# A change to a kernel

A Trainium2 kernel in raw Bass. Each change is traced through the code before it is run; then its result is given, and at the end why.

## The inputs

From the reference program:

~~~python
kernel_name = 'mk_xattn_ffn_d2_seqx_r4_f7cc3b'
~~~

The reference program's inputs, by name, type and shape:

~~~text
x: float32 [4, 512, 256]
ctx_1024: float32 [4, 512, 256]
mask_1x1xSxS_fk0: float32 [1, 1, 512, 512]
mask_Bx1x1xS_ff1: float32 [4, 1, 1, 512]
L0_xattn_wq1: float32 [256, 256]
L0_xattn_bq1: float32 [256]
L0_xattn_wk1: float32 [256, 256]
L0_xattn_bk1: float32 [256]
L0_xattn_wv1: float32 [256, 256]
L0_xattn_bv1: float32 [256]
L0_xattn_wo1: float32 [256, 256]
L0_xattn_bo1: float32 [256]
L0_xattn_wq2: float32 [256, 256]
L0_xattn_bq2: float32 [256]
L0_xattn_wk2: float32 [256, 256]
L0_xattn_bk2: float32 [256]
L0_xattn_wv2: float32 [256, 256]
L0_xattn_bv2: float32 [256]
L0_xattn_wo2: float32 [256, 256]
L0_xattn_bo2: float32 [256]
L0_xattn_w_ff1: float32 [256, 1024]
L0_xattn_b_ff1: float32 [1024]
L0_xattn_w_ff2: float32 [1024, 256]
L0_xattn_b_ff2: float32 [256]
L0_xattn_g1: float32 [256]
L0_xattn_be1: float32 [256]
L0_xattn_g2: float32 [256]
L0_xattn_be2: float32 [256]
L0_xattn_g3: float32 [256]
L0_xattn_be3: float32 [256]
L0_ffn_weight_q: int8 [256, 256]
L0_ffn_weight_scale: float32 [256]
L0_ffn_bias: float32 [256]
L1_xattn_wq_w: float32 [256, 256]
L1_xattn_wq_b: float32 [256]
L1_xattn_wk_w: float32 [256, 256]
L1_xattn_wk_b: float32 [256]
L1_xattn_wv_w: float32 [256, 256]
L1_xattn_wv_b: float32 [256]
L1_xattn_dense_w: float32 [256, 256]
L1_xattn_dense_b: float32 [256]
L1_ffn_router_w: float32 [16, 256]
L1_ffn_gate_up_w: float32 [16, 256, 512]
L1_ffn_down_w: float32 [16, 256, 256]
L1_ffn_shared_gate_w: float32 [512, 256]
L1_ffn_shared_up_w: float32 [512, 256]
L1_ffn_shared_down_w: float32 [256, 512]
~~~

## The kernel

This version passes the check below. Parts that the changes do not touch are left out, as marked.

~~~python
import itertools
from contextlib import ExitStack
import concourse.bass as bass
from concourse import mybir
ALU = mybir.AluOpType
ACT = mybir.ActivationFunctionType
AX = mybir.AxisListType
F32 = mybir.dt.float32
BF16 = mybir.dt.bfloat16
I8 = mybir.dt.int8
I32 = mybir.dt.int32
U32 = mybir.dt.uint32
B, S, D, H = 4, 512, 256, 16
DEPTH = D // H
P = 128
QT = S // P
# ... lines 17 to 19 left out
NE, EH = 16, 256
SH = 512
# ... lines 22 to 36 left out
HT = SH // P
TOPK = 2
TILES = 2 * B * S // P + NE - 1
# ... lines 40 to 301 left out
def build(nc, x, ctxT, am, amT, pmrow, pmcol, wqkv, wo, bqk, brow, bff1, wff1, wff2, wi8,
# ... lines 303 to 320 left out
    with ExitStack() as phase:
# ... lines 322 to 346 left out
        before = sb("before", [P, P], BF16)
        R = [acc[:, p * QT:(p + 1) * QT, :] for p in range(B)]
# ... lines 349 to 358 left out
        hid = [ff_h[:, HT * p:HT * (p + 1), :] for p in range(EARLY_SHARED)]
# ... lines 360 to 447 left out
        EARLY, LATE = 2 * 16, 4 * 16
# ... lines 449 to 453 left out
        with nc.Block() as block:
# ... lines 455 to 588 left out
            def _(pool):
# ... lines 590 to 637 left out
                def norm(p, t):
                    pool.wait_ge(hn_ready[p], 4)
                    if (p, t) == (0, 0):
                        pool.wait_ge(late_in, LATE)
# ... lines 642 to 669 left out
                def affine(p, i, half):
                    if (p, i) == (0, 1):
                        pool.wait_ge(late_in, LATE)
                    pool.wait_ge(hn_ready[p], i + 1)
                    rows = R[p][:, 2 * half:2 * half + 2, :]
                    for op, row_of in ((ALU.mult, GAIN), (ALU.add, BETA)):
                        ins = pool.tensor_tensor(rows, rows, b_row[:, row_of + i - 1, :].unsqueeze(1)
# ... lines 677 to 681 left out
                def residual(p, i, half):
# ... lines 683 to 689 left out
                    rows = R[p][:, 2 * half:2 * half + 2, :]
                    ins = pool.tensor_tensor(rows, rows, b_row[:, row_of, :].unsqueeze(1)
# ... lines 692 to 722 left out
            def _(act):
# ... lines 724 to 772 left out
                for kind, *at in ORDER:
# ... lines 774 to 798 left out
                    elif kind == "swish":
                        p, m = at
                        i = p * HT + m
                        if i >= 2:
                            read_done(act, ("up", (i - 2) // HT, (i - 2) % HT))
# ... lines 804 to 810 left out
            def _(pe):
# ... lines 812 to 925 left out
                for kind, *at in ORDER:
# ... lines 927 to 943 left out
                    elif kind == "col":
                        n, what, m, kd = at
                        if n == B:
                            pe.wait_ge(late_in, LATE)
# ... lines 948 to 952 left out
                    elif kind == "out":
                        n, half, i = at
                        if n == 0 and half == 0:
                            pe.wait_ge(late_in, LATE)
# ... lines 957 to 972 left out
                    elif kind == "down":
                        read_done(pe, ("up", p, HT - 1))
                        tokens(("down", *at[0:2]), at[1], hid[p], s_dn, HT, (at[2],))
# ... lines 976 to 1004 left out
            def _(dve):
# ... lines 1006 to 1016 left out
                def statistics(p, i, half):
# ... lines 1018 to 1020 left out
                    if i == 4:
                        dve.wait_ge(norm_ready, QT * p + 2 * half + 2)
                        dve.wait_ge(again_in[p], 16)
                        rows = slice(2 * half, 2 * half + 2)
                        link(dve.tensor_tensor(R[p][:, rows, :], R[p][:, rows, :], T[p][:, rows, :], ALU.add))
# ... lines 1026 to 1134 left out
                def hidden(p, m):
                    i = p * HT + m
# ... lines 1137 to 1139 left out
                for kind, *at in ORDER:
# ... lines 1141 to 1169 left out
                        add("out", n, R[p], (R if a == 2 else T)[p], at[1])
                    elif kind == "ffadd":
                        dve.wait_ge(res_ready[p], RES[2])
                        add("ff2", p, R[p], T[p], at[1])
                    elif kind == "hid":
                        hidden(*at)
                    elif kind == "sadd":
                        dve.wait_ge(hn_ready[p], NORMS)
                        add("down", p, R[p], R[p], at[1])
                    elif kind == "i8turned":
                        m = bank_of(("i8T", p))
                        left(dve.tensor_copy(xqT[p].rearrange("p k s -> p (k s)"), m[:, :].bitcast(BF16)),
                             ("i8T", p))
                    elif kind == "i8add":
                        half = at[1]
                        m = bank_of(("i8", p, half))
                        for i in range(2):
                            t = 2 * half + i
                            ins = dve.scalar_tensor_tensor(out=T[p][:, t, :], in0=m[:, i * D:(i + 1) * D],
                                                           scalar=xscale[p][:, t:t + 1], in1=b_row[:, I8S, :],
                                                           op0=ALU.mult, op1=ALU.mult)
                        left(ins, ("i8", p, half))
                        read_done(dve, ("i8", p, half))
                        dve.wait_ge(res_ready[p], RES[4])
                        rows = slice(2 * half, 2 * half + 2)
                        link(dve.tensor_tensor(R[p][:, rows, :], T[p][:, rows, :], R[p][:, rows, :], ALU.add))
                    elif kind == "top":
                        m = bank_of(("logits", p))
                        left(dve.tensor_copy(lg[:, :, :].rearrange("p t e -> p (t e)"), m[:, 0:QT * NE]),
                             ("logits", p))
                        read_done(dve, ("logits", p))
                        if p:
                            dve.wait_ge(gate_sem[p - 1], 1)
                        else:
                            dve.wait_ge(consts_pool, 9)
                        for t in range(QT):
                            ins = dve.max(top[:, t, :], lg[:, t, :])
                        ins.then_inc(top_ready[p], 1)
                        dve.wait_ge(top_ready[p], 1)
                        for t in range(QT):
                            ins = dve.max_index(topi[:, t, :], top[:, t, :], lg[:, t, :])
                        link(ins)
                        link(dve.tensor_copy(route[p][:, :, 0:2], topi[:, :, 0:2]))
                        for t in range(QT):
                            for k in range(2):
                                ins = dve.tensor_scalar(sel[p % 2][:, k, t, :], iota_e[:, :], route[p][:, t, k:k + 1],
                                                        None, ALU.is_equal)
                        link(ins)
                        dve.tensor_tensor(both[p % 2][:, :, :], sel[p % 2][:, 0, :, :], sel[p % 2][:, 1, :, :],
                                          ALU.add).then_inc(both_ready[p], 1)
                    elif kind == "route":
                        dve.wait_ge(gate_sem[p], 1)
                        link(dve.tensor_scalar(gate_e[p][:, :, :], gate_e[p][:, :, :], 1.0, None, ALU.add))
                        dve.reciprocal(tags[:, p * QT:(p + 1) * QT, :, 1], gate_e[p][:, :, :])
                        m = bank_of(("rank", p))[:, 0:(QT + 1) * NE].rearrange("p (t e) -> p t e", e=NE)
                        link(dve.tensor_tensor(ranks[:, :, :], m[:, 0:QT, :],
                                               cnt[:, :].unsqueeze(1).broadcast_to([P, QT, NE]), ALU.add))
                        ins = dve.tensor_tensor(cnt[:, :], m[:, QT, :], cnt[:, :], ALU.add)
                        left(ins, ("rank", p))
                        read_done(dve, ("rank", p))
                        link(dve.tensor_tensor(sel[p % 2][:, :, :, :], sel[p % 2][:, :, :, :],
                                               ranks[:, :, :].unsqueeze(1).broadcast_to([P, 2, QT, NE]), ALU.mult))
                        link(dve.tensor_reduce(route[p][:, :, 2:4].rearrange("p t k -> p k t"), sel[p % 2][:, :, :, :],
                                               AX.X, ALU.add))
                        link(dve.scalar_tensor_tensor(out=slotf[:, :, :], in0=route[p][:, :, 0:2], scalar=float(SLOTS),
                                                      in1=route[p][:, :, 2:4], op0=ALU.mult, op1=ALU.add))
                        if p == 0:
                            dve.wait_ge(consts_pool, 11)
                        dve.tensor_copy(slot[:, p * QT:(p + 1) * QT, :], slotf[:, :, :]).then_inc(route_ready[p], 1)
    experts(nc, cnt, identf, acc, tags, slot, hT_last, s_gu, s_dn, swish, tagged, t_scr, tag_scr,
            gate_up, down, out)
def experts(nc, cnt, identf, acc, tags, slot, hT_last, s_gu, s_dn, sg, tagged, t_scr, tag_scr,
            gate_up, down, out):
    with ExitStack() as phase:
        def sb(name, shape, dt):
            return phase.enter_context(nc.sbuf_tensor(name, shape, dt))
        def sem(name):
            return phase.enter_context(nc.semaphore(name))
        NX = 33
        ROWS_SEM = 8
# ... lines 1250 to 1255 stand in the diff
        hid = sb("hid2", [P, 2, HT, S], F32)
        w_now = hid[:, 1, :, :].rearrange("p (i k) n -> p i k n", i=2)
        iota_t = sb("iota_t", [1, TILES], F32)
        iota_p = sb("iota_p", [P, 1], F32)
        ones_e = sb("ones_e", [P, NE], F32)
        ntile = sb("ntile", [P, NE], F32)
        end = sb("end", [P, NE], F32)
        past = sb("past", [1, TILES, NE], F32)
        texp = sb("texp", [1, TILES], F32)
        gone = sb("gone", [P, NE], F32)
        gone_tiles = sb("gone_tiles", [P, NE], F32)
        which = sb("which", [P, 1], F32)
        before_it = sb("before_it", [P, 1], F32)
        table_row = sb("table_row", [P, 1], U32)
        table = sb("table", [TILES, P, 2], F32)
        tag = sb("tag", [P, TILES], F32)
        gate = sb("gate", [P, TILES], F32)
        first_of = sb("first_of", [1, TILES], F32)
        landed = sb("landed", [1, TILES + 2], F32)
        landings = sb("landings", [1, TILES], I32)
        home = sb("home", [P, TILES], U32)
        token = sb("token", [P, TILES], U32)
        xr = sb("xr", [P, NX, D], F32)
        spare = [h.rearrange("p k (a n) -> p (k a) n", n=D) for h in hT_last[0:2]]
        spare.append(s_gu.rearrange("p i k (a n) -> p (i k a) n", n=D))
        homes = [xr[:, i, :] for i in range(NX)] + [h[:, i, :] for h in spare for i in range(h.shape[1])]
        homes_free = NX * [0] + 4 * [HT] + 4 * [2 * HT] + 8 * [3 * HT]
        xT = sb("xT", [P, 3, KD, P], F32)
        sgt = sb("sgt", [P, 2, EH], F32)
        ht = sb("ht", [P, 2, EH // P, P], F32)
        yt = sb("yt", [P, NY, D], F32)
        bank = [phase.enter_context(nc.psum_tensor(f"ebank{i}", [P, 512], F32)) for i in range(8)]
        w_in = sem("w_in")
        consts = sem("consts")
        row_ready = sem("row_ready")
        table_in = sem("table_in")
        table_turned = sem("table_turned")
        token_ready = sem("token_ready")
        up_full = sem("up_full")
        sg_done = sem("sg_done")
        hid_done = sem("hid_done")
        y_full = sem("y_full")
        y_read = sem("y_read")
        chain2 = sem("chain2")
        xr_in = [sem(f"xr_in{i}") for i in range(ROWS_SEM)]
        xT_full = sem("xT_full")
        xT_read = sem("xT_read")
        gu_full = sem("gu_full")
        staged = sem("staged")
        sg_ready = sem("sg_ready")
        h_ready = sem("h_ready")
        yt_full = sem("yt_full")
        yt_read = sem("yt_read")
        sum_out = [sem(f"sum_out{i}") for i in range(NY)]
        rows_out = sem("rows_out")
        landings_ready = sem("landings_ready")
        apart = sem("apart")
        tokens_of = t_scr.rearrange("b s n -> (b s) n")
        table_of = tag_scr.rearrange("(r q) c -> r (q c)", q=P)
        sums = out.rearrange("b s n -> (b s) n")
        def rows_landed(s):
            if s < NY:
                return sum_out[s], 16
            return xr_in[(s - NY) % ROWS_SEM], 16 * ((s - NY) // ROWS_SEM + 1)
        with nc.Block() as block:
            @block.sync
            def _(sp):
                sp.wait_ge(table_in, 16)
                for n in range(NE):
                    sp.dma_start(w_gu[:, n, :, :], gate_up[n].rearrange("(k p) n -> p k n", p=P)).then_inc(w_in, 16)
                    sp.dma_start(w_dn[:, n, :, :], down[n].rearrange("(k p) n -> p k n", p=P)).then_inc(w_in, 16)
                o = out.rearrange("b (t p) n -> b p t n", p=P)
                for b in range(B):
                    if b >= EARLY_SHARED:
                        sp.wait_ge(y_read, (b - EARLY_SHARED + 1) * QT)
                    sp.dma_start(o[b], acc[:, b * QT:(b + 1) * QT, :]).then_inc(rows_out, 16)
                sp.wait_ge(landings_ready, 1)
                for s in range(1, TILES):
                    sp.wait_ge(sum_out[(s - 1) % NY],
                               sp.value_load(landings[0:1, s:s + 1], min_val=16, max_val=8 * TILES))
                    sp.sem_inc(apart, 1)
                for i in range(NY):
                    sp.wait_ge(sum_out[i], 16 + 16 * ((TILES + NY - 1 - i) // NY))
            @block.gpsimd
            def _(pool):
                pool.iota(iota_t[:, :], [[1, TILES]], base=0, channel_multiplier=0,
                          allow_small_or_imprecise_dtypes=True).then_inc(consts, 1)
                pool.iota(iota_p[:, :], [[0, 1]], base=0, channel_multiplier=1,
                          allow_small_or_imprecise_dtypes=True).then_inc(consts, 1)
                pool.memset(table[:, :, :], NOWHERE).then_inc(consts, 1)
                pool.iota(landed[0:1, 1:TILES + 2], [[16, (TILES + 1) // NY], [0, NY]], base=16, channel_multiplier=0,
                          allow_small_or_imprecise_dtypes=True).then_inc(consts, 1)
                pool.wait_ge(consts, 4)
                pool.wait_ge(row_ready, 1)
                pool.wait_ge(tagged, 32 * TT)
                pool.indirect_dma_start(table[:, :, :].rearrange("s p c -> s (p c)"), None, table_of,
                                        bass.IndirectOffsetOnAxis(table_row[0:TILES, 0:1], 0),
                                        bounds_check=NE * SLOTS // P - 1, oob_is_err=False).then_inc(table_in, 16)
                pool.wait_ge(token_ready, 1)
                def rows(s):
                    landed_on, count = rows_landed(s)
                    if count > 16:
                        pool.wait_ge(landed_on, count - 16)
                    if homes_free[s]:
# ... lines 1360 to 1366 stand in the diff
                    if s:
                        pool.wait_ge(apart, s)
                    pool.wait_ge(yt_read, s + 1)
# ... lines 1370 to 1375 stand in the diff
                    act.wait_ge(up_full, n + 1)
                    if n >= 2:
                        act.wait_ge(hid_done, n - 1)
                    act.activation(sg[:, n % 2, :], bank[(n % 2) * 2][:, :], ACT.Silu).then_inc(sg_done, 1)
                def stage(s):
                    e = act.value_load(tile_expert[0:1, s:s + 1], min_val=0, max_val=NE - 1)
                    act.activation(w_now[:, s % 2, :, :].rearrange("p k n -> p (k n)"),
                                   w_gu[:, bass.ds(e, 1), :, :].rearrange("p a k n -> p (a k n)"),
                                   ACT.Identity).then_inc(staged, 1)
                act.wait_ge(w_in, 32 * NE)
                act.wait_ge(y_full, (LATE - 1) * QT)
                stage(0)
                stage(1)
                for s in range(TILES + 1):
                    if s < TILES:
                        act.wait_ge(gu_full, s + 1)
                        if s >= 2:
                            act.wait_ge(h_ready, s - 1)
                        act.activation(sgt[:, s % 2, :], bank[2 + s % 2][:, 0:EH], ACT.Silu).then_inc(sg_ready, 1)
                    if s + 2 < TILES:
                        stage(s + 2)
                    if s >= 1:
                        n = s - 1
                        act.wait_ge(yt_full, n + 1)
                        if n >= NY:
                            act.wait_ge(sum_out[n % NY], 16 + 16 * (n // NY))
                        act.activation(yt[:, n % NY, :], bank[4 + n % 4][:, 0:D], ACT.Identity,
                                       scale=gate[:, n:n + 1]).then_inc(yt_read, 1)
            @block.tensor
            def _(pe):
                def down_products(c):
                    pe.wait_ge(hid_done, HT * (c + 1))
                    for t in range(QT):
                        n = c * QT + t
                        if n >= 4:
                            pe.wait_ge(y_read, n - 3)
                        if n == QT - 1:
                            pe.wait_ge(token_ready, 1)
                        for k in range(HT):
                            ins = pe.matmul(bank[4 + n % 4][:, 0:D], hid[:, c % 2, k, t * P:(t + 1) * P],
                                            s_dn[:, k, :], start=(k == 0), stop=(k == HT - 1))
                        ins.then_inc(y_full, 1)
                def turn_table():
                    pe.wait_ge(table_in, 16)
                    for i in range(2):
                        ins = pe.transpose(bank[7][:, i * TILES:(i + 1) * TILES], table[:, :, i],
                                           identf[0:TILES, 0:TILES])
                    ins.then_inc(table_turned, 1)
                for c in range(LATE):
                    for m in range(HT):
                        n = c * HT + m
                        if n >= 2:
                            pe.wait_ge(hid_done, n - 1)
                        for i in range(2):
                            for k in range(KD):
                                ins = pe.matmul(bank[(n % 2) * 2 + i][:, :], s_gu[:, i, k, m * P:(m + 1) * P],
                                                hT_last[c][:, k, :], start=(k == 0), stop=(k == KD - 1))
                        ins.then_inc(up_full, 1)
                        if c and m == 0:
                            down_products(c - 1)
                        if (c, m) == TURNED_AT:
                            turn_table()
                def turn_rows(s):
                    pe.wait_ge(*rows_landed(s))
                    if s >= 2:
                        pe.wait_ge(xT_read, s - 1)
                    for k in range(KD):
                        ins = pe.transpose(bank[s % 2][:, k * P:(k + 1) * P], homes[s][:, k * P:(k + 1) * P],
                                           identf[:, :])
                    ins.then_inc(xT_full, 1)
                def gate_up_product(s):
                    pe.wait_ge(xT_read, s + 1)
                    pe.wait_ge(staged, s + 1)
                    if s >= 2:
                        pe.wait_ge(h_ready, s - 1)
                    for m in range(2 * EH // P):
                        for k in range(KD):
                            ins = pe.matmul(bank[2 + s % 2][:, m * P:(m + 1) * P],
                                            w_now[:, s % 2, k, m * P:(m + 1) * P],
                                            xT[:, s % 3, k, :], start=(k == 0), stop=(k == KD - 1))
# ... lines 1456 to 1465 left out
                pe.wait_ge(hid_done, LATE * HT - 1)
                turn_rows(0)
                turn_rows(1)
                down_products(LATE - 1)
                pe.wait_ge(w_in, 32 * NE)
                expert = []
                for s in range(TILES + 1):
                    if s < TILES:
                        expert.append(pe.value_load(tile_expert[0:1, s:s + 1], min_val=0, max_val=NE - 1))
                        gate_up_product(s)
                    if s + 2 < TILES:
                        turn_rows(s + 2)
                    if s == 1:
                        pe.wait_ge(y_read, LATE * QT)
# ... lines 1480 to 1482 left out
            def _(dve):
# ... lines 1484 to 1502 left out
                def tile_experts():
                    link(dve.tensor_tensor(past[:, :, :], iota_t[0:1, :].unsqueeze(2).broadcast_to([1, TILES, NE]),
                                           end[0:1, :].unsqueeze(1).broadcast_to([1, TILES, NE]), ALU.is_ge))
# ... lines 1506 to 1509 left out
                    link(dve.tensor_tensor(first_of[:, 1:TILES], texp[:, 1:TILES], texp[:, 0:TILES - 1], ALU.not_equal))
                    link(dve.scalar_tensor_tensor(out=first_of[:, 1:TILES], in0=first_of[:, 1:TILES], scalar=16.0,
                                                  in1=landed[:, 1:TILES], op0=ALU.mult, op1=ALU.add))
                    dve.tensor_copy(landings[:, 1:TILES], first_of[:, 1:TILES]).then_inc(landings_ready, 1)
                def addresses():
                    dve.wait_ge(table_turned, 1)
                    dve.tensor_copy(gate[:, :], bank[7][:, TILES:2 * TILES])
                    link(dve.tensor_copy(tag[:, :], bank[7][:, 0:TILES]))
                    dve.tensor_copy(home[:, :], tag[:, :])
                    dve.tensor_scalar(token[:, :], tag[:, :], SLOTS - 1.0, None, ALU.min).then_inc(token_ready, 1)
                def add_shared(c):
                    for t in range(QT):
# ... lines 1522 to 1524 left out
                        dve.tensor_tensor(acc[:, r, :], bank[4 + n % 4][:, 0:D], acc[:, r, :], ALU.add)\
                            .then_inc(y_read, 1)
                places()
                for c in range(LATE):
                    for m in range(HT):
                        n = c * HT + m
                        dve.wait_ge(sg_done, n + 1)
# ... lines 1532 to 1547 left out
                add_shared(LATE - 1)
                for s in range(TILES):
# ... lines 1550 to 1554 left out
                    if s + 2 < TILES:
# ... lines 1556 to 1590 left out
~~~

## The check

Each version is built for the chip and then run in the instruction-level simulator with its race detector on. The run must end, and the outputs must be finite and agree with the reference within bounds. A version can fail by a data race, a semaphore race, a deadlock, NaN or inf, wrong values, a read of memory that it has not written, or a refusal by the build. The simulator fills memory that was never written with NaN and refuses most reads of bytes that still belong to an earlier tile.

## Change 1, to the kernel above

~~~diff
--- before.py
+++ after.py
@@ -1250,6 +1250,7 @@
         NY = 4
         LATE = B - EARLY_SHARED
         TURNED_AT = (0, 2)
+        AHEAD = 34
         w_gu = sb("w_gu", [P, NE, KD, 2 * EH], F32)
         w_dn = sb("w_dn", [P, NE, EH // P, D], F32)
         tile_expert = sb("tile_expert", [1, TILES], I32)
@@ -1360,7 +1361,12 @@
                         pool.wait_ge(up_full, homes_free[s])
                     pool.indirect_dma_start(homes[s], None, tokens_of,
                                             bass.IndirectOffsetOnAxis(token[:, s:s + 1], 0)).then_inc(landed_on, 16)
-                for s in range(TILES):
+                for s in range(AHEAD):
+                    c, i = divmod(max(s - ROWS_SEM, 0), QT + 2 * (HT - 1))
+                    if s >= ROWS_SEM and i < QT:
+                        pool.wait_ge(y_read, c * QT + i + 1)
+                    elif i >= QT and i % 2 == 0:
+                        pool.wait_ge(sg_done, (c + 1) * HT + 2 + (i - QT) // 2)
                     rows(s)
                 pool.wait_ge(rows_out, 16 * B)
                 for s in range(TILES):
@@ -1370,6 +1376,8 @@
                     pool.indirect_dma_start(sums, bass.IndirectOffsetOnAxis(home[:, s:s + 1], 0),
                                             yt[:, s % NY, :], None, bounds_check=SLOTS - 1, oob_is_err=False,
                                             compute_op=ALU.add).then_inc(sum_out[s % NY], 16)
+                    if s % 2 == 0 and AHEAD + s // 2 < TILES:
+                        rows(AHEAD + s // 2)
             @block.scalar
             def _(act):
                 for n in range(LATE * HT):
~~~

### Trace

1. The hunks in order.
   - A constant `AHEAD = 34` is added.
   - The pool gather loop `for s in range(TILES)` becomes `for s in range(AHEAD)`, with `divmod`-driven waits on `y_read` and `sg_done` before `rows(s)`. It touches `homes[s]`, `xr_in` and `sum_out`.
   - In the pool's scatter loop, `rows(AHEAD + s // 2)` is issued after every even `s`, so homes 34 to 46 are filled late.

2. Constants. `TILES = 2 * B * S // P + NE - 1` is 32 + 15 = 47. QT = 4, HT = 4, NY = 4, ROWS_SEM = 8, NX = 33. `EARLY_SHARED` is set in lines left out, so LATE = B - EARLY_SHARED must be found from use.
   - `rows(s)` waits `up_full` at `homes_free[s]`, whose largest value is 3 * HT = 12 at s = 41 and above, within 47 tiles.
   - `up_full` is incremented once per (c, m), LATE * HT in all, so LATE below 3 would hang the passing kernel.
   - LATE = 4 would let the gathers into the `s_gu` homes start after 12 products, while c = 3 still reads `s_gu[:, i, k, ...]`; that would race in the passing kernel.
   - LATE is therefore 3, which fits `hT_last[0:2]` being freed at HT and 2 * HT.

3. Coverage of the rows. Are all 47 gathers still issued exactly once? The first loop gives 0 to 33; the second gives 34 + s // 2 for even s while below 47, so s = 0, 2, ..., 24 gives 34 to 46. The set is complete and in rising order, so the `xr_in` counts in `rows_landed` still match.

4. The new waits, by hand, with period QT + 2 * (HT - 1) = 10.
   - s = 0 to 7: `max(s - ROWS_SEM, 0)` is 0, so c = 0 and i = 0. The first branch needs s >= 8 and the second needs i >= 4, so there is no wait.
   - s = 8 to 11: i = 0 to 3, `y_read` at 1 to 4.
   - s = 12, 14, 16: i = 4, 6, 8, `sg_done` at 4 + 2 + 0, 1, 2 = 6, 7, 8.
   - s = 18 to 21: c = 1, `y_read` at 5 to 8.
   - s = 22, 24, 26: `sg_done` at 10, 11, 12.
   - s = 28 to 31: c = 2, `y_read` at 9 to 12.
   - s = 32: divmod(24, 10) = (2, 4), so `sg_done` at 3 * 4 + 2 = 14.
   - s = 33: i = 5 is odd, no wait.

5. Can the `y_read` waits be met? `add_shared(c)` does `.then_inc(y_read, 1)` for each t, giving 12 for three chunks. The last four need `down_products(2)`, which the PE issues after `turn_rows(0)` and `turn_rows(1)`. Those need gathers 0 and 1, issued with no new wait. Nothing here depends on a later gather, so 12 is reachable.

6. Can `sg_done` reach 14? Its only printed producer is the scalar engine's `act.activation(sg[:, n % 2, :], ...).then_inc(sg_done, 1)` under `for n in range(LATE * HT)`, which is 12 increments. The second activation loop increments `sg_ready`, a different semaphore. The vector engine's `dve.wait_ge(sg_done, n + 1)` only reads it. The value stops at 12, so the wait at s = 32 can never be met.

7. What hangs behind it? The pool's stream stops before `rows(32)`, and so never reaches `pool.wait_ge(rows_out, 16 * B)` or any scatter into `sums`. The PE stops at `turn_rows(32)` at the latest, and the scalar engine earlier: at n = 4 `act.wait_ge(sum_out[n % NY], 16 + 16 * (n // NY))` asks 32 of `sum_out[0]`, which holds only the gather's 16. The sync engine waits on `sum_out` as well.

8. Is there an earlier fault? Up to s = 31 the gathers keep their order, buffers and `up_full` guards; waits were only added. The moved gathers 34 to 46 would come later than before, but they are never reached. No new operand or storage appears, so the build has nothing new to refuse.

9. Weighing. The pool's wait for 14 on a semaphore that ends at 12 is met on every schedule and comes before any moved gather. The forecast is a deadlock at s = 32.

Verdict before the run: it deadlocks (chance of passing: 3 in 100).

### Result

The version deadlocked.

~~~text
DeadlockException: Deadlock detected!
simulate(): machine quiescent with 6 timeline(s) still parked — deadlock:
  Core 0: PL is stuck at I-14981 (EventSemaphore, just before kernel.py:1362): sg_done (Sem212) is 12 and must be >= 14. Everything found on this core that adds to it has run; ACT I-15325 (Activation, kernel.py:1387) is the last in program order.
  Core 0: DVE is stuck at I-18483 (EventSemaphore, just before kernel.py:1561): sg_ready (Sem229) is 6 and must be >= 7. ACT I-15485 (Activation, kernel.py:1402) would add 1, but comes 2 instructions after I-15482, where ACT is stuck; 40 more instructions would add to it.
  Core 0: ACT is stuck at I-15482 (Activation, kernel.py:1410): sum_out0 (Sem233) is 16 and must be >= 32. PL I-14994 (DMACopy, kernel.py:1376) would add 16, but comes 8 instructions after I-14981, where PL is stuck; 11 more instructions would add to it.
  Core 0: PE is stuck at I-16771 (EventSemaphore, just before kernel.py:1470): h_ready (Sem230) is 6 and must be >= 7. DVE I-18484 (TensorTensor, kernel.py:1561) would add 1, but comes 1 instruction after I-18483, where DVE is stuck; 40 more instructions would add to it.
  Core 0: SP is stuck at I-14366 (EventSemaphore, just before kernel.py:1336): sum_out3 (Sem236) is 16 and must be >= 32. PL I-15019 (DMACopy, kernel.py:1376) would add 16, but comes 23 instructions after I-14981, where PL is stuck; 10 more instructions would add to it.
~~~

## Trying a fix

Step 6 found it: the message's PL wait is `sg_done` stuck at 12 below 14, asked at s = 32 with c = 2. The pacing formula names a fourth chunk, beyond LATE = 3. A repair must confine `sg_done` waits to values with a following chunk; the `y_read` waits are sound.

~~~diff
--- before.py
+++ after.py
@@ -1366,5 +1366,5 @@
                     if s >= ROWS_SEM and i < QT:
                         pool.wait_ge(y_read, c * QT + i + 1)
-                    elif i >= QT and i % 2 == 0:
+                    elif i >= QT and i % 2 == 0 and c + 1 < LATE:
                         pool.wait_ge(sg_done, (c + 1) * HT + 2 + (i - QT) // 2)
                     rows(s)
~~~

Only the wait for 14 goes; the largest left is 12, at s = 26. Gathers 32 and 33 still follow `y_read` at 12 and their own guards. The risk is the unreached late gathers: row 34 + s // 2 needs scatter s, whose `yt_read` comes in iteration s + 1, while the PE turns that row in iteration 32 + s // 2, never earlier. Homes stay distinct and `xr_in` counts stay in order, so a pass is likely. Chance of passing: 93 in 100.

The patched version passed the check.

The run confirms that, with the wait for 14 gone, the pool gets past s = 32 and gathers 34 to 46 run without a race or deadlock; the patched version was not run on a chip. The patch cures the fault and adds no order. It gives up only the pacing wait at s = 32: gathers 32 and 33 follow the `y_read` wait for 12. The printed code shows no second place to mend.

## Why change 1 failed

A wait's target may not exceed the total that its producers add, here LATE * HT from the scalar loop. Pacing by the next chunk has no meaning in the last one.

The wait guarded nothing at s = 32: `homes_free[32]` is 0, and the kernel before the change issued that gather without it.

A chip would hang too: the count comes from the code, and the Trainium skill's page on debugging hangs lists unsatisfiable semaphore waits among the usual causes.

The trace in hindsight. The forecast was right. Step 6 decided it, after step 4 had run the `divmod` as far as s = 32. Step 7's account of where the scalar engine parks holds, and so does its "at the latest" for the PE, which parked earlier, on `h_ready`. LATE = 3 in step 2 was inferred, because `EARLY_SHARED` is left out; the final `sg_done` count of 12 = 3 * 4 settles it. The gathers from 34 on were not reached in the failing run; the patched version issued them and passed.

To carry over. When a loop gains waits whose target is computed from a chunk index, evaluate the target in the last chunk and compare it with the total number of increments the producer's loop makes; a target that looks one chunk ahead has no producer there.
